# A change to a kernel

A Trainium2 kernel in raw Bass. Each change is traced through the code before it is run; then its result is given, and at the end why.

## The inputs

From the reference program:

~~~python
kernel_name = 'mk_seq_preln_d1_jaxref_r2_230921'
_drawn_inputs = setup_inputs
def setup_inputs(seed: int=0):
    np.random.seed(seed)
    _w = jnp.asarray
    def _L0_attn_setup():
        import jax, jax.numpy as jnp
        from jax import lax
        import numpy as np
        B, S, D, H = (4, 1024, 512, 16)
        HD = D // H
        EPS = 1e-08
        LN_EPS = 1e-05
        key = jax.random.key(seed)
        ks = jax.random.split(key, 8)
        sc = 1.0 / np.sqrt(D)
        return {'x': jax.random.normal(ks[0], (B, S, D), jnp.float32), 'time_mix_r': jnp.full((1, 1, D), 0.5, jnp.float32), 'time_mix_k': jnp.full((1, 1, D), 0.5, jnp.float32), 'time_mix_v': jnp.full((1, 1, D), 0.5, jnp.float32), 'W_r': jax.random.normal(ks[1], (D, D), jnp.float32) * sc, 'W_k': jax.random.normal(ks[2], (D, D), jnp.float32) * sc, 'W_v': jax.random.normal(ks[3], (D, D), jnp.float32) * sc, 'W_o': jax.random.normal(ks[4], (D, D), jnp.float32) * sc, 'time_decay': jax.random.normal(ks[5], (H, HD), jnp.float32) * 0.1 - 5.0, 'time_first': jax.random.normal(ks[6], (H, HD), jnp.float32) * 0.1, 'ln_gamma': jnp.ones((D,), jnp.float32), 'ln_beta': jnp.zeros((D,), jnp.float32)}
    _L0_attn_in = _L0_attn_setup()
    def _L0_ffn_setup():
        import jax, jax.numpy as jnp
        import numpy as np
        D_MODEL = 512
        D_FF = 1408
        N_EXPERTS = 8
        key = jax.random.key(seed)
        k_in, k1, k2, k3 = jax.random.split(key, 4)
        scale = 0.02
        inputs = jax.random.normal(k_in, (4, N_EXPERTS * 1024, D_MODEL), dtype=jnp.float32)
        w1 = jax.random.normal(k1, (N_EXPERTS, D_MODEL, D_FF), dtype=jnp.float32) * scale
        w3 = jax.random.normal(k3, (N_EXPERTS, D_MODEL, D_FF), dtype=jnp.float32) * scale
        w2 = jax.random.normal(k2, (N_EXPERTS, D_FF, D_MODEL), dtype=jnp.float32) * scale
        return {'inputs': inputs, 'w1': w1, 'w3': w3, 'w2': w2}
    _L0_ffn_in = _L0_ffn_setup()
    _d = {'L0_attn_x': _L0_attn_in['x'], 'L0_attn_time_mix_r': _L0_attn_in['time_mix_r'], 'L0_attn_time_mix_k': _L0_attn_in['time_mix_k'], 'L0_attn_time_mix_v': _L0_attn_in['time_mix_v'], 'L0_attn_W_r': _L0_attn_in['W_r'], 'L0_attn_W_k': _L0_attn_in['W_k'], 'L0_attn_W_v': _L0_attn_in['W_v'], 'L0_attn_W_o': _L0_attn_in['W_o'], 'L0_attn_time_decay': _L0_attn_in['time_decay'], 'L0_attn_time_first': _L0_attn_in['time_first'], 'L0_attn_ln_gamma': _L0_attn_in['ln_gamma'], 'L0_attn_ln_beta': _L0_attn_in['ln_beta'], 'L0_ffn_w1': _L0_ffn_in['w1'], 'L0_ffn_w3': _L0_ffn_in['w3'], 'L0_ffn_w2': _L0_ffn_in['w2']}
    _x0 = _d['L0_attn_x']
    _d['L0_attn_x'] = jax.random.normal(jax.random.fold_in(jax.random.key(seed), 1), (4, 2048, 512), dtype=_x0.dtype)
    del _x0
    return _d
def setup_inputs(seed=0):
    import zlib
    import numpy as np
    out = dict(_drawn_inputs(seed))
    spreads = {'L0_attn_time_mix_r': (0.5, 0.2),
     'L0_attn_time_mix_k': (0.5, 0.2),
     'L0_attn_time_mix_v': (0.5, 0.2),
     'L0_attn_ln_gamma': (1.0, 0.2),
     'L0_attn_ln_beta': (0.0, 0.1)}
    factors = {'L0_attn_time_decay': 31.984, 'L0_attn_time_first': 54.661}
    for name, (base, spread) in spreads.items():
        noise = np.random.default_rng([zlib.crc32(name.encode()), seed]).standard_normal(out[name].shape)
        drawn = base * np.exp(spread * noise) if base else spread * noise
        out[name] = jnp.asarray(drawn.astype(out[name].dtype))
    for name, factor in factors.items():
        out[name] = (out[name] * factor).astype(out[name].dtype)
    return out
~~~

## The kernel

This version passes the check below. Parts that the changes do not touch are left out, as marked.

~~~python
from contextlib import ExitStack
import concourse.bass as bass
from concourse import mybir
ALU = mybir.AluOpType
ACT = mybir.ActivationFunctionType
F32 = mybir.dt.float32
F32R = mybir.dt.float32r
P = 128
T = 512
EPS = 1e-8
LN_EPS = 1e-5
LOWEST = -1e38
LOG_EXP = "natural_log_exp_and_others"
KIND_K, KIND_V, KIND_R = range(3)
def known(count):
    return max(count, 0) if isinstance(count, int) else count
FREE = 4
class Step:
    def __init__(self, b, i, per_batch):
        self.b, self.i, self.per_batch = b, i, per_batch
    def nth(self, n, of, ahead=0):
        return self.b * (self.per_batch * of) + ((self.i + ahead) * of + n)
def time_mixing(nc, sem, x, mix_in, wT_in, decay_in, first_in, gamma_in, beta_in, x2):
    B, S, D = x.shape
    C = D // P
# ... lines 26 to 31 stand in the diff
        def psum(name, shape):
            return ctx.enter_context(nc.psum_tensor(name, shape, F32))
        w_hi = sb("w_hi", [P, 4, C, D], F32R)
        w_lo = sb("w_lo", [P, 4, C, D], F32R)
# ... lines 36 to 39 left out
        mixc = sb("mixc", [P, 3, C])
# ... lines 41 to 46 left out
        xin = sb("xin", [P, 2, D])
        bn_x = sb("bn_x", [P, 2, 6])
        mv_x = sb("mv_x", [P, 2, 2])
        ln_x = sb("ln_x", [P, 2])
# ... lines 51 to 57 stand in the diff
        vv = sb("vv", [P, C, T])
        sig = sb("sig", [P, C, T])
        M = sb("M", [P, 2, 1 + T])
        A = sb("A", [P, 2, T])
        E = sb("E", [P, 2, T])
        S_ = sb("S_", [P, 2, 1 + T])
# ... lines 64 to 66 left out
        logm_c = sb("logm_c", [P, C])
        acc_c = sb("acc_c", [P, C])
        rw = sb("rw", [P, C, S])
# ... lines 70 to 74 left out
        var_h = sb("var_h", [P, C])
        ln_h = sb("ln_h", [P, C])
        rstd_h = sb("rstd_h", [P, C])
# ... lines 78 to 95 stand in the diff
            sem, ("xbn", "xstat", "xlog", "xrstd", "xnormed", "x_turned", "shift_kept", "xT_made", "diff_made"))
        (mix_made, hi_made, lo_made, chunk_used, kind_summed, kind_out) = map(
            sem, ("mix_made", "hi_made", "lo_made", "chunk_used", "kind_summed", "kind_out"))
        (start_set, peak_in, peak_made, peak_kept, fade_arg, fade_made, fresh_arg, fresh_made,
         mass_made, mass_kept, log_made, logm_in, logm_made, logm_kept, gap_made) = map(
            sem, ("start_set", "peak_in", "peak_made", "peak_kept", "fade_arg", "fade_made", "fresh_arg", "fresh_made",
                  "mass_made", "mass_kept", "log_made", "logm_in", "logm_made", "logm_kept", "gap_made"))
        (keep_made, add_made, e1_made, e2_made, keep_arg, addv_made, acc_in, acc_made, acc_kept,
         e1_arg, e2_arg, add_arg, den_made, e1a_made, e2v_made, num_made, gated, den_log, den_inv, rw_made, rw_bn) = map(
            sem, ("keep_made", "add_made", "e1_made", "e2_made", "keep_arg", "addv_made", "acc_in", "acc_made", "acc_kept",
                  "e1_arg", "e2_arg", "add_arg", "den_made", "e1a_made", "e2v_made", "num_made", "gated", "den_log", "den_inv",
                  "rw_made", "rw_bn"))
        (chan_stats, head_sum, head_copied, dev_made, dev_sq, dev_sum, head_var, head_log, head_rstd,
         scale_made, shift_mul, shift_made, y_made, yhi_made, ylo_made, out_summed, x2_made) = map(
            sem, ("chan_stats", "head_sum", "head_copied", "dev_made", "dev_sq", "dev_sum", "head_var", "head_log",
                  "head_rstd", "scale_made", "shift_mul", "shift_made", "y_made", "yhi_made", "ylo_made",
                  "out_summed", "x2_made"))
        x_tiles = x.rearrange("b (n p) d -> (b n) p d", p=P)
        x2_tiles = x2.rearrange("(n p) d -> n p d", p=P)
        stage = rw[:, :, 0:D]
        def whole(program, eng):
            program(0, True, True, False)
            with eng.Fori(1, B - 1) as b:
                program(b, True, True, True)
            program(B - 1, True, False, True)
            program(B, False, False, True)
# ... lines 122 to 130 stand in the diff
            with nc.allow_non_contiguous_dma(reason="per-channel vectors, once"):
                for n, m in enumerate(mix_in):
                    sp.dma_start(mixc[:, n, :], m.rearrange("(c p) -> p c", p=P)).then_inc(const_loaded, 16)
                for tile, src in ((decay, decay_in), (bonus, first_in), (gamma, gamma_in), (beta, beta_in)):
                    sp.dma_start(tile[:], src.rearrange("(c p) -> p c", p=P)).then_inc(const_loaded, 16)
            def load_x(s, n, ahead):
                sp.wait_ge(x_turned, known(s.nth(n - 1, TT, ahead)))
                tile = x_tiles[bass.ds(s.b * (NB * TT) + ((s.i + ahead) * TT + n), 1)]
                sp.dma_start(xin[:, n % 2:n % 2 + 1, :], tile.rearrange("o p d -> p o d")).then_inc(x_loaded[n % 2], 16)
            first = Step(0, 0, NB)
            load_x(first, 0, 0)
            load_x(first, 1, 0)
            for n in range(4):
                sp.wait_ge(w_lo_made, C * n)
                sp.dma_start(stage, wT_in[n].rearrange("(c p) d -> p c d", p=P)).then_inc(w_loaded, 16)
                if n == 0:
                    load_x(first, 2, 0)
# ... lines 148 to 155 stand in the diff
                    if here and (more or i < NB - 1):
                        load_x(s, 2, 1)
                        load_x(s, 3, 1)
                    if here and (more or i < NB - 2):
                        load_x(s, 0, 2)
                        load_x(s, 1, 2)
                    if behind:
                        for n in range(TT + 2):
                            if n < TT:
                                sp.wait_ge(x2_made, known(s.nth(n - 1, TT, -NB) + FREE))
                                tile = x_tiles[bass.ds(b * (NB * TT) + ((i - NB) * TT + n), 1)]
                                sp.dma_start(xres[:, n % 2:n % 2 + 1, :],
                                             tile.rearrange("o p d -> p o d")).then_inc(xres_loaded[n % 2], 16)
                            if n >= 2:
# ... lines 170 to 179 stand in the diff
            g_.memset(ident[:], 0.0).then_inc(ident_zero, 1)
            g_.memset(same_head[:], 1.0 / HD).then_inc(ident_zero, 1)
            pool.wait_ge(ident_zero, 2)
            g_.affine_select(out=ident[:], in_=ident[:], compare_op=ALU.not_equal, fill=1.0, base=0,
                             pattern=[[-1, P]], channel_multiplier=1).then_inc(ident_made, 1)
            heads = same_head[:].rearrange("p (h k) -> p h k", k=HD)
            g_.affine_select(out=heads, in_=heads, compare_op=ALU.is_ge, fill=0.0, base=0,
                             pattern=[[-HD, P // HD], [0, HD]], channel_multiplier=1).then_inc(ident_made, 1)
            pool.wait_ge(ident_made, 2)
            g_.affine_select(out=heads, in_=heads, compare_op=ALU.is_ge, fill=0.0, base=HD - 1,
                             pattern=[[HD, P // HD], [0, HD]], channel_multiplier=-1).then_inc(ident_made, 1)
            for n in range(4):
                for c in range(C):
                    pool.wait_ge(w_hi_made, C * n + c + 1)
                    g_.tensor_tensor(w_lo[:, n, c, :], stage[:, c, :], w_hi[:, n, c, :].bitcast(F32),
# ... lines 195 to 201 stand in the diff
                pool.wait_ge(acc_made, known(s.nth(g - 1, C)))
                g_.tensor_tensor(E[:, g % 2, :], kk[:, g, :], M[:, g % 2, 1:], ALU.subtract).then_inc(fresh_arg, 1)
            def log_mass(s, g):
                pool.wait_ge(log_made, known(s.nth(g + 1, C)))
                g_.tensor_tensor(S_[:, g % 2, 1:], M[:, g % 2, 1:], S_[:, g % 2, 1:], ALU.add).then_inc(logm_made, 1)
            def weigh(s, g):
                pool.wait_ge(den_made, known(s.nth(g + 1, C)))
                pool.wait_ge(acc_kept, known(s.nth(g + 1, C)))
# ... lines 210 to 251 stand in the diff
                    mix_low(first, kind, 0, c)
            whole(program, pool)
        @block.tensor
        def _(pe):
            def turn(s, n, ahead=0):
                pe.wait_ge(xnormed, known(s.nth(n + 1, TT, ahead)))
                pe.wait_ge(xT_made, known(s.nth(n - 1, TT, ahead)))
# ... lines 259 to 261 left out
            def project(s, kind, ahead=0):
                for c in range(C):
                    pe.wait_ge(lo_made, known(s.nth(C * kind + c + 1, 3 * C, ahead)))
                    for g in range(C):
                        if c == 0:
                            pe.wait_ge(kind_out, known(s.nth(C * kind + g + 1 - C, 3 * C, ahead)))
                        cols = slice(g * P, (g + 1) * P)
                        hi, lo = w_hi[:, kind, c, cols], w_lo[:, kind, c, cols]
                        pe.matmul(acc_ps[g][:], hi, mix_hi[:, c, :], start=(c == 0), stop=False)
                        pe.matmul(acc_ps[g][:], hi, mix_lo[:, c, :], start=False, stop=False)
                        mm = pe.matmul(acc_ps[g][:], lo, mix_hi[:, c, :], start=False, stop=(c == C - 1))
# ... lines 273 to 276 left out
            def head_sums(b):
                pe.wait_ge(chan_stats, b * 1)
                pe.wait_ge(x2_made, known(Step(b, 0, NB).nth(-1, TT, -NB) + FREE))
                pe.matmul(out_ps[0][:, 0:2 * C], same_head[:], mv_rw[:].rearrange("p a c -> p (a c)"),
                          start=True, stop=True).then_inc(head_sum, 1)
# ... lines 282 to 295 stand in the diff
                mm.then_inc(out_summed, 1)
            def program(b, here, more, behind):
                for i in range(NB):
                    s = Step(b, i, NB)
                    ahead = here and (more or i < NB - 1)
# ... lines 301 to 303 left out
                    if here:
                        project(s, KIND_R)
                    if behind and i == 0:
                        head_sums(b)
# ... lines 308 to 319 stand in the diff
            for n in range(TT):
                turn(first, n)
            pe.wait_ge(w_lo_made, 4 * C)
# ... lines 323 to 326 left out
        def _(act):
            f = nc.scalar.activation
            act.preload_act_table_set(LOG_EXP)
            def copy_turned(s, n, ahead=0):
                act.wait_ge(x_turned, known(s.nth(n + 1, TT, ahead)))
                if n == 0:
                    act.wait_ge(shift_kept, known(s.nth(1, 1, ahead)))
                f(xT[:, :, 1 + n * P:1 + (n + 1) * P], tp_ps[n % 2][:], ACT.Copy).then_inc(xT_made, 1)
# ... lines 335 to 339 left out
            def mix_high(s, kind, ahead, c):
                act.wait_ge(mix_made, known(s.nth(C * kind + c + 1, 3 * C, ahead)))
                if c < C - 1:
# ... lines 343 to 349 stand in the diff
                f(kk[:, g, :], acc_ps[g][:], ACT.Copy).then_inc(kind_out, 1)
            def copy_v(s, g, ahead=0):
                act.wait_ge(kind_summed, known(s.nth(C * KIND_V + g + 1, 3 * C, ahead)))
                act.wait_ge(e2v_made, known(s.nth(g + 1, C, ahead - 1)))
                f(vv[:, g, :], acc_ps[g][:], ACT.Copy).then_inc(kind_out, 1)
            def copy_r(s, g):
                act.wait_ge(kind_summed, known(s.nth(C * KIND_R + g + 1, 3 * C)))
                act.wait_ge(gated, known(s.nth(g + 1, C, -1)))
                f(sig[:, g, :], acc_ps[g][:], ACT.Sigmoid).then_inc(kind_out, 1)
            def fade(s, g):
                act.wait_ge(fade_arg, known(s.nth(g + 1, C)))
                f(A[:, g % 2, :], A[:, g % 2, :], ACT.Exp).then_inc(fade_made, 1)
# ... lines 362 to 364 left out
            def mass_log(s, g):
                act.wait_ge(mass_kept, known(s.nth(g + 1, C)))
                f(S_[:, g % 2, 1:], S_[:, g % 2, 1:], ACT.Ln, bias=eps[:]).then_inc(log_made, 1)
            def gates(s, g):
                j, n = g % 2, known(s.nth(g + 1, C))
                act.wait_ge(logm_kept, n)
                f(S_[:, j, 1:], M[:, j, 0:T], ACT.Relu, bias=bonus[:, g:g + 1], scale=-1.0).then_inc(e1_arg, 1)
                act.wait_ge(keep_arg, n)
                f(A[:, j, :], A[:, j, :], ACT.Exp).then_inc(keep_made, 1)
# ... lines 374 to 377 left out
                f(S_[:, j, 1:], S_[:, j, 1:], ACT.Exp, scale=-1.0).then_inc(e1_made, 1)
                act.wait_ge(e2_arg, n)
                f(M[:, j, 0:T], M[:, j, 0:T], ACT.Exp, scale=-1.0).then_inc(e2_made, 1)
            def inverse(s, g):
                act.wait_ge(den_made, known(s.nth(g + 1, C)))
                f(A[:, g % 2, :], A[:, g % 2, :], ACT.Ln).then_inc(den_log, 1)
                act.wait_ge(den_log, known(s.nth(g + 1, C)))
                f(A[:, g % 2, :], A[:, g % 2, :], ACT.Exp, scale=-1.0).then_inc(den_inv, 1)
            def head_rstds(b):
                act.wait_ge(head_var, b * 1)
# ... lines 388 to 412 stand in the diff
                        if here:
                            mass_log(s, g)
                        if ahead and g < 2:
# ... lines 416 to 437 stand in the diff
                        if here and g == 1:
                            for n in range(C):
                                copy_r(s, n)
# ... lines 441 to 447 left out
            first = Step(0, 0, NB)
            for n in range(4):
                act.wait_ge(w_loaded, 16 * (n + 1))
                for c in range(C):
                    f(w_hi[:, n, c, :], stage[:, c, :], ACT.Copy).then_inc(w_hi_made, 1)
                if n == 0:
                    for pair in range(2):
                        x_rstd(first, pair)
                        copy_turned(first, 2 * pair)
                        copy_turned(first, 2 * pair + 1)
            for c in range(C):
                mix_high(first, KIND_K, 0, c)
            for g in range(C):
                copy_k(first, g)
            for c in range(C):
                mix_high(first, KIND_V, 0, c)
            whole(program, act)
        @block.vector
        def _(dve):
# ... lines 467 to 469 left out
            dve.sem_inc(x2_made, FREE)
            def x_stats(s, pair, ahead=0):
                for n in (2 * pair, 2 * pair + 1):
                    dve.wait_ge(x_loaded[n % 2], known(s.nth(n // 2 + 1, TT // 2, ahead) * 16))
                    v.bn_stats(bn_x[:, n % 2, :], xin[:, n % 2, :]).then_inc(xbn, 1)
                for n in (2 * pair, 2 * pair + 1):
                    dve.wait_ge(xbn, known(s.nth(n + 1, TT, ahead)))
                    dve.sem_inc(passed, 1)
                    ins = v.bn_aggr(mv_x[:, n % 2, :], bn_x[:, n % 2, :])
                ins.then_inc(xstat, 1)
            def x_norm(s, pair, ahead=0):
                dve.wait_ge(xrstd, known(s.nth(pair + 1, 2, ahead)))
                for n in (2 * pair, 2 * pair + 1):
                    v.tensor_scalar(xin[:, n % 2, :], xin[:, n % 2, :], mv_x[:, n % 2, 0:1], rstd_x[:, n % 2:n % 2 + 1],
                                    ALU.subtract, ALU.mult).then_inc(xnormed, 1)
            def keep_shift(s, ahead=0):
                dve.wait_ge(mix_made, known(s.nth(0, 3 * C, ahead)))
                if (s.i + ahead) % NB == 0:
                    v.memset(xT[:, :, 0:1], 0.0).then_inc(shift_kept, 1)
                else:
                    v.tensor_copy(xT[:, :, 0:1], xT[:, :, T:T + 1]).then_inc(shift_kept, 1)
            def difference(s, ahead=0):
                dve.wait_ge(xT_made, known(s.nth(TT, TT, ahead)))
                for c in range(C):
# ... lines 494 to 501 stand in the diff
                    ins = v.memset(tile[:], value)
                ins.then_inc(start_set, 1)
            def peak(s, g):
                j = g % 2
                if s.i == 0 and g == 0:
                    start_front()
                    dve.wait_ge(start_set, s.b + 1)
                dve.wait_ge(num_made, known(s.nth(g - 1, C)))
                v.tensor_copy(M[:, j, 0:1], peak_c[:, g:g + 1]).then_inc(peak_in, 1)
                dve.wait_ge(kind_out, known(s.nth(C * KIND_K + g + 1, 3 * C)))
                v.tensor_tensor_scan(M[:, j, 1:], decay[:, g:g + 1].to_broadcast([P, T]), kk[:, g, :],
                                     peak_c[:, g:g + 1], ALU.add, ALU.max).then_inc(peak_made, 1)
            def fade(s, g):
                j = g % 2
                dve.wait_ge(peak_made, known(s.nth(g + 1, C)))
                dve.wait_ge(rw_made, known(s.nth(g - 1, C)))
                v.scalar_tensor_tensor(A[:, j, :], M[:, j, 0:T], decay[:, g:g + 1], M[:, j, 1:],
                                       ALU.add, ALU.subtract).then_inc(fade_arg, 1)
                v.tensor_copy(peak_c[:, g:g + 1], M[:, j, T:T + 1]).then_inc(peak_kept, 1)
            def mass(s, g):
                j = g % 2
                dve.wait_ge(fresh_made, known(s.nth(g + 1, C)))
                v.tensor_tensor_scan(S_[:, j, 1:], A[:, j, :], E[:, j, :], mass_c[:, g:g + 1],
                                     ALU.mult, ALU.add).then_inc(mass_made, 1)
                v.tensor_copy(S_[:, j, 0:1], logm_c[:, g:g + 1]).then_inc(logm_in, 1)
                dve.wait_ge(mass_made, known(s.nth(g + 1, C)))
                v.tensor_copy(mass_c[:, g:g + 1], S_[:, j, T:T + 1]).then_inc(mass_kept, 1)
            def gap(s, g):
# ... lines 530 to 532 left out
                v.tensor_tensor(M[:, j, 0:T], S_[:, j, 0:T], kk[:, g, :], ALU.subtract).then_inc(gap_made, 1)
                v.tensor_copy(logm_c[:, g:g + 1], S_[:, j, T:T + 1]).then_inc(logm_kept, 1)
                dve.wait_ge(gap_made, known(s.nth(g + 1, C)))
                v.tensor_scalar(A[:, j, :], M[:, j, 0:T], decay[:, g:g + 1], 0.0, ALU.add, ALU.min).then_inc(keep_arg, 1)
                v.tensor_scalar(E[:, j, :], M[:, j, 0:T], decay[:, g:g + 1], 0.0, ALU.add, ALU.max).then_inc(add_arg, 1)
            def add_v(s, g):
# ... lines 539 to 541 left out
                v.tensor_tensor(E[:, j, :], E[:, j, :], vv[:, g, :], ALU.mult).then_inc(addv_made, 1)
            def accumulate(s, g):
# ... lines 544 to 547 left out
                v.tensor_tensor_scan(acc[:, j, 1:], A[:, j, :], E[:, j, :], acc_c[:, g:g + 1],
                                     ALU.mult, ALU.add).then_inc(acc_made, 1)
            def denominator(s, g):
# ... lines 551 to 553 left out
                v.scalar_tensor_tensor(A[:, j, :], M[:, j, 0:T], EPS, S_[:, j, 1:],
                                       ALU.add, ALU.add).then_inc(den_made, 1)
                v.tensor_copy(acc_c[:, g:g + 1], acc[:, j, T:T + 1]).then_inc(acc_kept, 1)
            def numerator(s, g):
                j = g % 2
                dve.wait_ge(e2v_made, known(s.nth(g + 1, C)))
# ... lines 560 to 571 stand in the diff
                dve.sem_inc(passed, 1)
                for g in range(C):
                    ins = v.bn_aggr(mv_rw[:, :, g], bn_rw[:, g].rearrange("p n k -> p (n k)"))
                ins.then_inc(chan_stats, 1)
            def head_deviation(b):
                dve.wait_ge(head_sum, b * 1)
                v.tensor_copy(mv_head[:].rearrange("p a c -> p (a c)"), out_ps[0][:, 0:2 * C]).then_inc(head_copied, 1)
                dve.wait_ge(head_copied, b * 1)
                v.tensor_tensor(dev[:], mv_rw[:, 0, :], mv_head[:, 0, :], ALU.subtract).then_inc(dev_made, 1)
                dve.wait_ge(dev_made, b * 1)
                v.tensor_tensor(dev2[:], dev[:], dev[:], ALU.mult).then_inc(dev_sq, 1)
            def head_variance(b):
                dve.wait_ge(dev_sum, b * 1)
                v.tensor_tensor(var_h[:], out_ps[0][:, 2 * C:3 * C], mv_head[:, 1, :], ALU.add).then_inc(head_var, 1)
            def head_affine(b):
                dve.wait_ge(head_rstd, b * 1)
                v.tensor_tensor(scale_h[:], rstd_h[:], gamma[:], ALU.mult).then_inc(scale_made, 1)
                dve.wait_ge(scale_made, b * 1)
                v.tensor_tensor(mean_s[:], mv_head[:, 0, :], scale_h[:], ALU.mult).then_inc(shift_mul, 1)
                dve.wait_ge(shift_mul, b * 1)
# ... lines 592 to 628 stand in the diff
                        if ahead and g < 2:
                            x_stats(s, g, 1)
                        if here:
# ... lines 632 to 644 stand in the diff
                            head_variance(b)
                        if here:
                            gap(s, g)
                        if behind and g == 1 and i == 0:
                            head_affine(b)
                            normed(s)
                        if mixing:
                            mix(s, kind, by, 3)
                        if ahead and g == 0:
# ... lines 654 to 664 stand in the diff
            v.tensor_scalar(decay[:], neg_decay[:], -1.0, None, ALU.mult)
            v.tensor_scalar(neg_bonus[:], bonus[:], -1.0, None, ALU.mult).then_inc(bonus_neg, 1)
            dve.wait_ge(bonus_neg, 1)
            first = Step(0, 0, NB)
# ... lines 669 to 672 left out
            difference(first)
            for kind in (KIND_K, KIND_V):
                for c in range(C):
                    mix(first, kind, 0, c)
            whole(program, dve)
def feed_forward(nc, sem, x2, w1, w3, w2, out, B, S):
    E, D, F = w1.shape
    C = D // P
    FC = F // P
    CAP = S // E
    N = B * CAP
# ... lines 684 to 686 left out
    R = 3
    LN_AT = (0, 1, 3, 4)
    with ExitStack() as ctx:
        def sb(name, shape, dt=F32):
            return ctx.enter_context(nc.sbuf_tensor(name, shape, dt))
# ... lines 692 to 698 left out
        w2_in = sb("w2_in", [P, 2, D])
        w2_hi = sb("w2_hi", [P, FC, D], F32R)
        w2_lo = sb("w2_lo", [P, FC, D], F32R)
# ... lines 702 to 708 left out
        gated = sb("gated2", [P, 2, T])
# ... lines 710 to 712 left out
        xres = sb("xres2", [P, 2, D])
        xout = sb("xout2", [P, 2, D])
# ... lines 715 to 718 left out
        passed = sem("passed2")
        w13_loaded, w2_loaded, xt_loaded, res_loaded, out_stored = (
            [sem(f"{name}{n}") for n in range(2)]
            for name in ("w13_loaded", "w2_loaded", "xt_loaded", "res_loaded", "out_stored"))
        (id_zero, id_made, eps_made, w13_high, w13_low, w2_high, w2_low) = map(
            sem, ("id_zero", "id_made", "eps_made", "w13_high", "w13_low", "w2_high", "w2_low"))
        (bn_done, stat_done, log_done, rstd_done, norm_done, turned, xT_high, xT_low) = map(
            sem, ("bn_done", "stat_done", "log_done", "rstd_done", "norm_done", "turned", "xT_high", "xT_low"))
        (gate_summed, up_summed, silu_made, hid_made, hid_high, hid_low, down_summed, out_made) = map(
            sem, ("gate_summed", "up_summed", "silu_made", "hid_made", "hid_high", "hid_low", "down_summed", "out_made"))
# ... lines 729 to 745 left out
        def _(sp):
            for stored in out_stored:
                sp.sem_inc(stored, 16 * FREE)
            def load_w13(e, f):
                prev = ring(f, 2)
                e, f = e + f // FC, f % FC
                sp.wait_ge(w13_low, known((e * FC + (prev + 1)) * 2))
                for n, w in enumerate((w1, w3)):
                    src = w.rearrange("e (c p) f -> e p c f", p=P)[bass.ds(e, 1), :, :, f * P:(f + 1) * P]
                    sp.dma_start(w13_in[:, f % 2, n], src.rearrange("o p c f -> (o p) c f")).then_inc(w13_loaded[f % 2], 16)
            def load_w2(e, f):
                prev = ring(f, 2)
                e, f = e + f // FC, f % FC
                sp.wait_ge(w2_low, known(e * FC + (prev + 1)))
                src = w2[bass.ds(e, 1), f * P:(f + 1) * P, :]
                sp.dma_start(w2_in[:, f % 2], src.rearrange("o p d -> (o p) d")).then_inc(w2_loaded[f % 2], 16)
            def load_xt(e, m):
                sp.wait_ge(turned, known(e * NT + (m - 1) * TB))
                sp.dma_start(xt[:, m % 2], tokens(x2, e, m * TB, TB)).then_inc(xt_loaded[m % 2], 16)
# ... lines 765 to 773 left out
            def program(e, more):
# ... lines 775 to 779 left out
                for n in range(NT + 2):
                    if n < NT:
                        sp.wait_ge(out_made, known(e * NT + (n - 1 + FREE)))
                        sp.dma_start(xres[:, n % 2:n % 2 + 1], tokens(x2, e, n)).then_inc(res_loaded[n % 2], 16)
# ... lines 784 to 792 left out
        def _(pool):
            g_ = nc.gpsimd
# ... lines 795 to 816 left out
        def _(pe):
# ... lines 818 to 826 left out
            def products(bank, w, f, cols):
                for c in range(C):
                    hi, lo = w13_hi[:, f % R, w, c, :], w13_lo[:, f % R, w, c, :]
# ... lines 830 to 833 left out
            def gate_up(e):
                pe.wait_ge(xT_low, known(e * NT + NT))
                for f in range(FC):
                    pe.wait_ge(w13_low, known((e * FC + (f + 1)) * 2))
                    for h in range(NH):
                        k = NH * f + h
                        cols = slice(h * T, (h + 1) * T)
# ... lines 841 to 845 left out
            def down(e, n):
# ... lines 847 to 850 left out
                for f in range(FC):
                    hi, lo = hid_hi[:, n % 2, f, :], hid_lo[:, n % 2, f, :]
# ... lines 853 to 923 left out
        def _(dve):
# ... lines 925 to 943 left out
            def turned_low(e, m):
                for n in range(m * TB, (m + 1) * TB):
                    cols = slice(n * P, (n + 1) * P)
# ... lines 947 to 961 left out
            def residual(e, n):
                dve.wait_ge(down_summed, known(e * NT + (n + 1 + FREE)))
                dve.wait_ge(res_loaded[n % 2], known((e * (NT // 2) + (n // 2 + 1)) * 16))
                dve.wait_ge(out_stored[n % 2], known((e * (NT // 2) + (n // 2 + FREE)) * 16))
                v.tensor_tensor(xout[:, n % 2], down_ps[n % 2][:], xres[:, n % 2], ALU.add).then_inc(out_made, 1)
# ... lines 967 to 985 left out
def kernel(**inputs):
# ... lines 987 to 996 left out
    B, S, D = x.shape
    give("x", x)
    for kind in "rkv":
        give("mix_" + kind, np.asarray(inputs["L0_attn_time_mix_" + kind]).reshape(D))
    for kind in "rkvo":
# ... lines 1002 to 1008 left out
    with ExitStack() as ctx:
        def sem(name):
            return ctx.enter_context(nc.semaphore(name))
# ... lines 1012 to 1016 left out
~~~

## The check

Each version is built for the chip and then run in the instruction-level simulator with its race detector on. The run must end, and the outputs must be finite and agree with the reference within bounds. A version can fail by a data race, a semaphore race, a deadlock, NaN or inf, wrong values, a read of memory that it has not written, or a refusal by the build. The simulator fills memory that was never written with NaN and refuses most reads of bytes that still belong to an earlier tile.

## Change 1, to the kernel above

~~~diff
--- before.py
+++ after.py
@@ -26,6 +26,7 @@
     HD = 32
     NB = S // T
     TT = T // P
+    MIX = C - 1
     with ExitStack() as ctx:
         def sb(name, shape, dt=F32):
             return ctx.enter_context(nc.sbuf_tensor(name, shape, dt))
@@ -51,7 +52,7 @@
         rstd_x = sb("rstd_x", [P, 2])
         xT = sb("xT", [P, C, 1 + T])
         xd = sb("xd", [P, C, T])
-        mixed = sb("mixed", [P, 2, T])
+        mixed = sb("mixed", [P, MIX, T])
         mix_hi = sb("mix_hi", [P, C, T], F32R)
         mix_lo = sb("mix_lo", [P, C, T], F32R)
         kk = sb("kk", [P, C, T])
@@ -78,18 +79,19 @@
         scale_h = sb("scale_h", [P, C])
         mean_s = sb("mean_s", [P, C])
         shift_h = sb("shift_h", [P, C])
-        y_hi = sb("y_hi", [P, 2, C, T // 2], F32R)
-        y_lo = sb("y_lo", [P, 2, C, T // 2], F32R)
+        y = sb("y", [P, C, T])
+        y_hi = sb("y_hi", [P, 2, C, P], F32R)
+        y_lo = sb("y_lo", [P, 2, C, P], F32R)
         xres = sb("xres", [P, 2, D])
-        xout = sb("xout", [P, 2, D])
+        xout = sb("xout", [P, 1, D])
         acc_ps = [psum(f"acc_ps{g}", [P, T]) for g in range(C)]
         tp_ps = [psum(f"tp_ps{n}", [P, C, P]) for n in range(2)]
         out_ps = [psum(f"out_ps{n}", [P, D]) for n in range(2)]
         passed = sem("passed")
         const_loaded, w_loaded = sem("const_loaded"), sem("w_loaded")
         acc_start = sem("acc_start")
-        x_loaded, xres_loaded, x2_stored = (
-            [sem(f"{name}{n}") for n in range(2)] for name in ("x_loaded", "xres_loaded", "x2_stored"))
+        x_loaded, xres_loaded = ([sem(f"{name}{n}") for n in range(2)] for name in ("x_loaded", "xres_loaded"))
+        x2_stored = sem("x2_stored")
         (ident_zero, ident_made, w_hi_made, w_lo_made, decay_exp, const_made, bonus_neg) = map(
             sem, ("ident_zero", "ident_made", "w_hi_made", "w_lo_made", "decay_exp", "const_made", "bonus_neg"))
         (xbn, xstat, xlog, xrstd, xnormed, x_turned, shift_kept, xT_made, diff_made) = map(
@@ -122,9 +124,12 @@
         def groups(s, g):
             if g > 0:
                 return s, g - 1
-            if isinstance(s.b, int) and s.b == 0 and s.i == 0:
-                return None, None
             return Step(s.b, s.i - 1, NB), C - 1
+        def gated_in(s, g):
+            return {0: ((Step(s.b, s.i - 1, NB), C - 1),), 1: (), 2: ((s, 0), (s, 1)), 3: ((s, 2),)}[g]
+        def measured_in(s, g):
+            before = Step(s.b, s.i - 1, NB)
+            return {0: ((before, 2),), 1: ((before, 3),), 2: (), 3: ((s, 0), (s, 1))}[g]
         block = ctx.enter_context(nc.Block())
         @block.sync
         def _(sp):
@@ -148,8 +153,7 @@
                     load_x(first, 3, 0)
             load_x(first, 0, 1)
             load_x(first, 1, 1)
-            for stored in x2_stored:
-                sp.sem_inc(stored, 16 * FREE)
+            sp.sem_inc(x2_stored, 16 * FREE)
             def program(b, here, more, behind):
                 for i in range(NB):
                     s = Step(b, i, NB)
@@ -170,10 +174,9 @@
                                 sp.wait_ge(x2_made, known(s.nth(n - 1, TT, -NB) + FREE))
                                 tile = x2_tiles[bass.ds(b * (NB * TT) + ((i - NB) * TT + n - 2), 1)]
                                 sp.dma_start(tile.rearrange("o p d -> p o d"),
-                                             xout[:, n % 2:n % 2 + 1, :]).then_inc(x2_stored[n % 2], 16)
+                                             xout[:]).then_inc(x2_stored, 16)
             whole(program, sp)
-            for stored in x2_stored:
-                sp.wait_ge(stored, 16 * (B * NB * TT // 2 + FREE))
+            sp.wait_ge(x2_stored, 16 * (B * NB * TT + FREE))
         @block.gpsimd
         def _(pool):
             g_ = nc.gpsimd
@@ -195,7 +198,7 @@
                                      ALU.subtract).then_inc(w_lo_made, 1)
             def mix_low(s, kind, ahead, c):
                 pool.wait_ge(hi_made, known(s.nth(C * kind + c + 1, 3 * C, ahead)))
-                g_.tensor_tensor(mix_lo[:, c, :], mixed[:, c % 2, :], mix_hi[:, c, :].bitcast(F32),
+                g_.tensor_tensor(mix_lo[:, c, :], mixed[:, c % MIX, :], mix_hi[:, c, :].bitcast(F32),
                                  ALU.subtract).then_inc(lo_made, 1)
             def fresh_argument(s, g):
                 pool.wait_ge(peak_made, known(s.nth(g + 1, C)))
@@ -210,42 +213,53 @@
                 g_.tensor_tensor(S_[:, g % 2, 1:], S_[:, g % 2, 1:], acc[:, g % 2, 0:T], ALU.mult).then_inc(e1a_made, 1)
                 g_.tensor_tensor(M[:, g % 2, 0:T], M[:, g % 2, 0:T], vv[:, g, :], ALU.mult).then_inc(e2v_made, 1)
             def gate(s, g):
+                rows = slice(s.i % NB * T, (s.i % NB + 1) * T)
                 pool.wait_ge(kind_out, known(s.nth(C * KIND_R + g + 1, 3 * C)))
-                pool.wait_ge(den_inv, known(s.nth(g + 1, C)))
-                g_.tensor_tensor(A[:, g % 2, :], A[:, g % 2, :], sig[:, g, :], ALU.mult).then_inc(gated, 1)
-            def y_low(s):
-                for h in range(2):
-                    pool.wait_ge(yhi_made, known(s.nth(h + 1, 2, -NB)))
-                    g_.tensor_tensor(y_lo[:, h], rw[:, :, s.i * T + h * T // 2:s.i * T + (h + 1) * T // 2],
-                                     y_hi[:, h].bitcast(F32), ALU.subtract).then_inc(ylo_made, 1)
+                pool.wait_ge(rw_made, known(s.nth(g + 1, C)))
+                g_.tensor_tensor(rw[:, g, rows], rw[:, g, rows], sig[:, g, :], ALU.mult).then_inc(gated, 1)
+            def y_low(s, n):
+                pool.wait_ge(yhi_made, known(s.nth(n + 1, TT, -NB)))
+                g_.tensor_tensor(y_lo[:, n % 2], y[:, :, n * P:(n + 1) * P], y_hi[:, n % 2].bitcast(F32),
+                                 ALU.subtract).then_inc(ylo_made, 1)
             def program(b, here, more, behind):
                 for i in range(NB):
                     s = Step(b, i, NB)
                     ahead = here and (more or i < NB - 1)
                     for g in range(C):
                         sb_, gb = groups(s, g)
-                        back = sb_ is not None and (here or (i == 0 and g == 0))
+                        before = behind if i == 0 else here
+                        back = here if g > 0 else before
                         kind, by = {0: (KIND_R, 0), 1: (None, 0), 2: (KIND_K, 1), 3: (KIND_V, 1)}[g]
                         mixing = kind is not None and (ahead if by else here)
+                        gates_now = [pn for pn in gated_in(s, g) if (here if pn[0] is s else before)]
                         if here:
                             fresh_argument(s, g)
+                        if behind and i > 0 and g == 3:
+                            y_low(s, 2)
+                            y_low(s, 3)
+                        if mixing and g != 2:
+                            mix_low(s, kind, by, 0)
+                        for p, n in gates_now[:-1]:
+                            gate(p, n)
                         if back:
                             weigh(sb_, gb)
-                        if mixing:
-                            mix_low(s, kind, by, 0)
                         if here:
                             log_mass(s, g)
                         if mixing:
+                            if g == 2:
+                                mix_low(s, kind, by, 0)
                             mix_low(s, kind, by, 1)
-                        if behind and g == 1 and i == 0:
-                            y_low(s)
-                        if back:
-                            gate(sb_, gb)
+                        if behind and i > 0 and g == 1:
+                            y_low(s, 0)
+                            y_low(s, 1)
+                        for p, n in gates_now[-1:]:
+                            gate(p, n)
                         if mixing:
                             mix_low(s, kind, by, 2)
                             mix_low(s, kind, by, 3)
-                        if behind and g == 0 and i > 0:
-                            y_low(s)
+                        if behind and i == 0 and g >= 2:
+                            y_low(s, 2 * g - 4)
+                            y_low(s, 2 * g - 3)
             first = Step(0, 0, NB)
             for kind in (KIND_K, KIND_V):
                 for c in range(C):
@@ -282,14 +296,12 @@
                 pe.wait_ge(dev_sq, b * 1)
                 pe.matmul(out_ps[0][:, 2 * C:3 * C], same_head[:], dev2[:], start=True, stop=True).then_inc(dev_sum, 1)
             def out_product(s, n):
-                h, t = divmod(n, 2)
                 if n == 0:
                     pe.wait_ge(head_var, s.b * 1)
-                pe.wait_ge(ylo_made, known(s.nth(h + 1, 2, -NB)))
+                pe.wait_ge(ylo_made, known(s.nth(n + 1, TT, -NB)))
                 pe.wait_ge(x2_made, known(s.nth(n - 1, TT, -NB) + FREE))
-                cols = slice(t * P, (t + 1) * P)
                 for g in range(C):
-                    hi, lo = y_hi[:, h, g, cols], y_lo[:, h, g, cols]
+                    hi, lo = y_hi[:, n % 2, g, :], y_lo[:, n % 2, g, :]
                     pe.matmul(out_ps[n % 2][:], hi, w_hi[:, 3, g, :], start=(g == 0), stop=False)
                     pe.matmul(out_ps[n % 2][:], hi, w_lo[:, 3, g, :], start=False, stop=False)
                     mm = pe.matmul(out_ps[n % 2][:], lo, w_hi[:, 3, g, :], start=False, stop=(g == C - 1))
@@ -308,12 +320,22 @@
                     if ahead:
                         turn(s, 2, 1)
                         turn(s, 3, 1)
-                    if behind:
-                        for n in range(TT):
-                            out_product(s, n)
+                    if behind and i > 0:
+                        out_product(s, 0)
+                        out_product(s, 1)
                     if ahead:
                         project(s, KIND_K, 1)
+                    if behind and i == 0:
+                        out_product(s, 0)
+                        out_product(s, 1)
+                    if behind and i > 0:
+                        out_product(s, 2)
+                        out_product(s, 3)
+                    if ahead:
                         project(s, KIND_V, 1)
+                    if behind and i == 0:
+                        out_product(s, 2)
+                        out_product(s, 3)
             first = Step(0, 0, NB)
             pe.sem_inc(out_summed, FREE)
             pe.wait_ge(ident_made, 3)
@@ -343,7 +365,7 @@
                     act.wait_ge(chunk_used, known(s.nth((C - 1) * (kind - 1) + c + 1, 3 * (C - 1), ahead)))
                 else:
                     act.wait_ge(kind_summed, known(s.nth(C * kind, 3 * C, ahead)))
-                f(mix_hi[:, c, :], mixed[:, c % 2, :], ACT.Copy).then_inc(hi_made, 1)
+                f(mix_hi[:, c, :], mixed[:, c % MIX, :], ACT.Copy).then_inc(hi_made, 1)
             def copy_k(s, g, ahead=0):
                 act.wait_ge(kind_summed, known(s.nth(C * KIND_K + g + 1, 3 * C, ahead)))
                 act.wait_ge(gap_made, known(s.nth(g + 1, C, ahead - 1)))
@@ -388,25 +410,24 @@
                 f(ln_h[:], var_h[:], ACT.Ln, bias=ln_eps[:]).then_inc(head_log, 1)
                 act.wait_ge(head_log, b * 1)
                 f(rstd_h[:], ln_h[:], ACT.Exp, scale=-0.5).then_inc(head_rstd, 1)
-            def y_high(s):
+            def y_high(s, n):
                 act.wait_ge(y_made, known(s.nth(C, C, -NB)))
-                for h in range(2):
-                    act.wait_ge(out_summed, known(s.nth(2 * h + 2, TT, -NB - 1) + FREE))
-                    f(y_hi[:, h], rw[:, :, s.i * T + h * T // 2:s.i * T + (h + 1) * T // 2],
-                      ACT.Copy).then_inc(yhi_made, 1)
+                act.wait_ge(out_summed, known(s.nth(n - 1, TT, -NB) + FREE))
+                f(y_hi[:, n % 2], y[:, :, n * P:(n + 1) * P], ACT.Copy).then_inc(yhi_made, 1)
             def program(b, here, more, behind):
                 for i in range(NB):
                     s = Step(b, i, NB)
                     ahead = here and (more or i < NB - 1)
                     for g in range(C):
                         sb_, gb = groups(s, g)
-                        back = sb_ is not None and (here or (i == 0 and g == 0))
+                        before = behind if i == 0 else here
+                        back = here if g > 0 else before
                         kind, by = {0: (KIND_R, 0), 1: (None, 0), 2: (KIND_K, 1), 3: (KIND_V, 1)}[g]
                         mixing = kind is not None and (ahead if by else here)
                         if here:
                             fade(s, g)
                             fresh(s, g)
-                        if mixing:
+                        if mixing and g != 2:
                             mix_high(s, kind, by, 0)
                         if back:
                             inverse(sb_, gb)
@@ -416,22 +437,24 @@
                             x_rstd(s, g, 1)
                         if behind and g == 1 and i == 0:
                             head_rstds(b)
-                            y_high(s)
-                        if behind and g == 0 and i > 0:
-                            y_high(s)
+                        if behind and (i, g) == (0, 2) or behind and i > 0 and g == 0:
+                            y_high(s, 0)
+                            y_high(s, 1)
                         if mixing:
+                            if g == 2:
+                                mix_high(s, kind, by, 0)
                             mix_high(s, kind, by, 1)
                             mix_high(s, kind, by, 2)
-                        if ahead and g == 1:
-                            copy_turned(s, 0, 1)
-                            copy_turned(s, 1, 1)
                         if here:
                             gates(s, g)
+                        if behind and (i, g) == (0, 3) or behind and i > 0 and g == 2:
+                            y_high(s, 2)
+                            y_high(s, 3)
                         if mixing:
                             mix_high(s, kind, by, 3)
-                        if ahead and g == 1:
-                            copy_turned(s, 2, 1)
-                            copy_turned(s, 3, 1)
+                        if ahead and g < 2:
+                            copy_turned(s, 2 * g, 1)
+                            copy_turned(s, 2 * g + 1, 1)
                         if here and g == 0:
                             for n in range(C):
                                 copy_v(s, n)
@@ -494,8 +517,9 @@
                     v.tensor_tensor(xd[:, c, :], xT[:, c, 1:], xT[:, c, 0:T], ALU.subtract).then_inc(diff_made, 1)
             def mix(s, kind, ahead, c):
                 dve.wait_ge(diff_made, known(s.nth(c + 1, C, ahead)))
-                dve.wait_ge(lo_made, known(s.nth(C * kind + c - 1, 3 * C, ahead)))
-                v.scalar_tensor_tensor(mixed[:, c % 2, :], xd[:, c, :], mixc[:, kind, c:c + 1], xT[:, c, 0:T],
+                if c % MIX == 0:
+                    dve.wait_ge(lo_made, known(s.nth(C * kind + c // MIX, 3 * C, ahead)))
+                v.scalar_tensor_tensor(mixed[:, c % MIX, :], xd[:, c, :], mixc[:, kind, c:c + 1], xT[:, c, 0:T],
                                        ALU.mult, ALU.add).then_inc(mix_made, 1)
             def start_front():
                 for tile, value in ((peak_c, LOWEST), (logm_c, LOWEST), (mass_c, 1.0)):
@@ -560,12 +584,13 @@
                 v.tensor_tensor(S_[:, j, 1:], S_[:, j, 1:], M[:, j, 0:T], ALU.add).then_inc(num_made, 1)
             def result(s, g):
                 j, rows = g % 2, slice(s.i % NB * T, (s.i % NB + 1) * T)
+                dve.wait_ge(den_inv, known(s.nth(g + 1, C)))
+                dve.wait_ge(num_made, known(s.nth(g + 1, C)))
+                dve.wait_ge(y_made, known(s.nth(g + 1, C, -NB)))
+                v.tensor_tensor(rw[:, g, rows], S_[:, j, 1:], A[:, j, :], ALU.mult).then_inc(rw_made, 1)
+            def measure(s, g):
+                rows = slice(s.i % NB * T, (s.i % NB + 1) * T)
                 dve.wait_ge(gated, known(s.nth(g + 1, C)))
-                dve.wait_ge(num_made, known(s.nth(g + 1, C)))
-                if g == 0:
-                    dve.wait_ge(ylo_made, known(s.nth(2, 2, -NB)))
-                v.tensor_tensor(rw[:, g, rows], S_[:, j, 1:], A[:, j, :], ALU.mult).then_inc(rw_made, 1)
-                dve.wait_ge(rw_made, known(s.nth(g + 1, C)))
                 v.bn_stats(bn_rw[:, g, s.i % NB, :], rw[:, g, rows]).then_inc(rw_bn, 1)
             def channel_stats(b):
                 dve.wait_ge(rw_bn, b * (NB * C))
@@ -592,37 +617,39 @@
                 v.tensor_tensor(shift_h[:], beta[:], mean_s[:], ALU.subtract).then_inc(shift_made, 1)
                 dve.wait_ge(shift_made, b * 1)
             def normed(s):
+                dve.wait_ge(ylo_made, known(s.nth(TT, TT, -NB - 1)))
                 for g in range(C):
-                    part = rw[:, g, s.i * T:(s.i + 1) * T]
-                    v.tensor_scalar(part, part, scale_h[:, g:g + 1], shift_h[:, g:g + 1],
+                    v.tensor_scalar(y[:, g, :], rw[:, g, s.i * T:(s.i + 1) * T], scale_h[:, g:g + 1], shift_h[:, g:g + 1],
                                     ALU.mult, ALU.add).then_inc(y_made, 1)
             def residual(s, n):
                 dve.wait_ge(xres_loaded[n % 2], known(s.nth(n // 2 + 1, TT // 2, -NB) * 16))
-                dve.wait_ge(x2_stored[n % 2], known((s.nth(n // 2, TT // 2, -NB) + FREE) * 16))
+                dve.wait_ge(x2_stored, known((s.nth(n, TT, -NB) + FREE) * 16))
                 dve.wait_ge(out_summed, known(s.nth(n + 1, TT, -NB) + FREE))
-                v.tensor_tensor(xout[:, n % 2, :], out_ps[n % 2][:], xres[:, n % 2, :], ALU.add).then_inc(x2_made, 1)
+                v.tensor_tensor(xout[:, 0, :], out_ps[n % 2][:], xres[:, n % 2, :], ALU.add).then_inc(x2_made, 1)
             def program(b, here, more, behind):
                 for i in range(NB):
                     s = Step(b, i, NB)
                     ahead = here and (more or i < NB - 1)
                     for g in range(C):
                         sb_, gb = groups(s, g)
-                        back = sb_ is not None and (here or (i == 0 and g == 0))
+                        before = behind if i == 0 else here
+                        back = here if g > 0 else before
                         kind, by = {0: (KIND_R, 0), 1: (None, 0), 2: (KIND_K, 1), 3: (KIND_V, 1)}[g]
                         mixing = kind is not None and (ahead if by else here)
-                        if behind and g == 0 and i > 0:
-                            normed(s)
                         if here:
                             peak(s, g)
                         if back:
                             add_v(sb_, gb)
                         if here:
                             fade(s, g)
+                        for p, n in measured_in(s, g):
+                            if (here if p is s else before):
+                                measure(p, n)
+                        if behind and g == 1 and i == 0:
+                            channel_stats(b)
                         if back:
                             accumulate(sb_, gb)
-                        if ahead and g == 2:
-                            difference(s, 1)
-                        if mixing:
+                        if mixing and g != 2:
                             mix(s, kind, by, 0)
                         if back:
                             denominator(sb_, gb)
@@ -632,13 +659,22 @@
                             mass(s, g)
                         if behind and g == 1 and i == 0:
                             head_deviation(b)
+                        if behind and g == 0 and i > 0:
+                            normed(s)
+                        if ahead and g == 2:
+                            difference(s, 1)
+                            mix(s, kind, by, 0)
                         if mixing:
                             mix(s, kind, by, 1)
                             mix(s, kind, by, 2)
                         if ahead and g < 2:
                             x_norm(s, g, 1)
-                        if behind and g >= 2:
+                        if behind and i > 0 and g >= 2:
                             residual(s, 2 * g - 4)
+                        if behind and (i, g) == (0, 3):
+                            residual(s, 0)
+                        if behind and (i, g) == (1, 0):
+                            residual(Step(b, 0, NB), 2)
                         if back:
                             numerator(sb_, gb)
                         if behind and g == 1 and i == 0:
@@ -654,11 +690,13 @@
                             keep_shift(s, 1)
                         if back:
                             result(sb_, gb)
-                        if behind and g >= 2:
+                        if behind and i > 0 and g >= 2:
                             residual(s, 2 * g - 3)
+                        if behind and (i, g) == (0, 3):
+                            residual(s, 1)
+                        if behind and (i, g) == (1, 0):
+                            residual(Step(b, 0, NB), 3)
                         if i == 0 and g == 0:
-                            if behind:
-                                channel_stats(b)
                             v.memset(acc_c[:], 0.0).then_inc(acc_start, 1)
                             dve.wait_ge(acc_start, b + 1)
             dve.wait_ge(decay_exp, 1)
~~~

### Trace

**1. Hunks in order.**
- `MIX = C - 1` = 3; `mixed` goes from 2 slots to 3.
- New `y` [P,4,512]; `y_hi`/`y_lo` become two 128-column slots; `xout` has one slot; `x2_stored` is one semaphore.
- `groups` loses its None case; `gated_in` and `measured_in` are new.
- SP seeds, signals and finally waits on the single `x2_stored`.
- Pool: `mixed[c % MIX]`; `gate` now multiplies `rw` in place; `y_low(s, n)` is per 128 columns; new order.
- PE: `out_product` goes by token tile, placed differently for i = 0 and i > 0.
- ACT: `y_high(s, n)`; `copy_turned` is split over g = 0, 1; K's `mix_high` 0 comes later.
- DVE: `mix` wait, `result`, `measure`, `normed`, `residual`, and the placement of `channel_stats`, `difference` and residuals.

**2. Space and shapes.** Per partition: `mixed` +2048 bytes, `y` +8192, `y_hi` and `y_lo` -4096 each, `xout` -2048. The net is 0. `y[:, :, n*P:(n+1)*P]` and `y_hi[:, n % 2]` are both [128,4,128]. Pool touches only SBUF. `xout[:]` is [P,1,D], matching the rearranged tile.

**3. Three slots of `mixed`.** At c = 0 the wait is `lo_made >= 4*kind`, so every low part of the earlier kind is done and slots 0, 1, 2 are free. c = 1, 2 need nothing further. At c = 3, slot 0 is reused after `4*kind + 1`, the low of c = 0. ACT's read is covered because `mix_low` waits `hi_made`. In the Pool order, `mix_low` 0 always precedes the last gate, so DVE's c = 3 never depends on something behind that gate.

**4. One `xout` slot.** DVE seeds `x2_made` with 4, SP seeds `x2_stored` with 64. For batch 1, i = 0: residual 0 waits 64; residual 1 waits 80, store 0 complete. SP at n = 2 waits `x2_made >= 1 + 4`, met by residual 0, loads xres 2 into slot 0 and issues store 0. At n = 3 it needs residual 1, at n = 5 residual 3. Can two stores share the semaphore in flight, which the Trainium skill's DMA page warns against? Store 1 follows residual 1, which waited for store 0's full increment, so only one is ever outstanding. The last wait is 16*(64 + 4), equal to all increments.

**5. `result`, `gate`, `measure`.** `result` waits `den_inv`, `num_made` and `y_made` (g+1, one batch earlier), then writes `rw`. `gate` waits `rw_made` and `kind_out` for R; `measure` waits `gated`. A and S_ are now free at `rw_made`: DVE `fade` waits `rw_made` for g-2 before rewriting its slot. `sig` is rewritten by `copy_r` only after the previous step's `gated`. First trip: does `rw` still hold `stage`? PE waits `w_lo_made` 4*C before projecting, and `peak` waits `kind_out` from that, so staging reads are over.

**6. Coverage of groups.** Gates: (s,0),(s,1) at g = 2, (s,2) at g = 3, (s,3) at the next g = 0. Measures: (s,0),(s,1) at g = 3, then 2 and 3 in the next step's g = 0 and 1. At i = 0 `before` is `behind`, so program(0) skips them and program(B) runs them. `channel_stats` at (0,1) follows `measure(before, 3)`, with `rw_bn` = 16b. Rows for i = -1 use -1 % 4 = 3. For b = 1 in a register, the `y_made` wait is 16 - 20 + 4 = 0, not negative.

**7. Can the gates deadlock?** Pool at g = 2 issues `gate(s,0)`, `weigh(s,1)`, `log_mass`, `mix_low` 0 and 1, then `gate(s,1)`. That waits for `result(s,1)` at the end of DVE's g = 2, which needs `weigh(s,1)`, `log_mass` and `mix_low` 0, all earlier on Pool. At g = 0 `gate(before,3)` stands likewise. `copy_r` is at ACT g = 1, ahead of the first gate.

**8. `y`, `y_hi`, `y_lo`.** `normed` waits for all four `ylo_made` of the step before (b = 1, i = 0: 16 - 20 + 4 = 0). `y_low` waits `yhi_made`, so ACT's reads of `y` are covered as well. `y_high(n)` waits `out_summed >= nth(n-1) + 4`: product n-2 has finished with this slot of both halves. `normed` reads `rw` after all gates of the batch, and next-batch `result` of the same rows waits `y_made`.

**9. Output chain, i = 0.** `y_high` 0, 1 at ACT (0,2); `y_low` 0, 1 at Pool (0,2); products 0, 1 after project K, needing R's copies from ACT g = 1. DVE (0,3) takes residuals 0 and 1. `y_high` 2, 3 at (0,3) need products 0 and 1 only. Products 2, 3 need residuals 0 and 1; residuals 2, 3 come at (1,0). Does `normed` at (1,0) stop them? It needs `ylo_made` for 2, 3, which need neither residual 2 nor 3. `y_high(1)` at (1,0) needs product 3, needing only residual 1. No cycle.

**10. Output chain, i > 0.** `normed` and `y_high` 0, 1 at g = 0, `y_low` at g = 1, products 0, 1 before project K. Residuals 0, 1 at g = 2, `y_high` 2, 3 at ACT g = 2, `y_low` 2, 3 first thing in Pool g = 3, products 2, 3 before project V, residuals at g = 3. V's mix chunks depend on project K, which needs products 0, 1 only. It runs.

**11. SP across steps.** SP remains in step 0 until residual 3 at DVE (1,0). The next `load_x(s, 2, 1)` and tile 3 feed `x_stats` at DVE (1,1); step 2's tiles 0, 1 were loaded in step 0. No wait closes on itself.

**12. Earlier `copy_turned`.** At ACT g = 0 it waits `x_turned` and `shift_kept`. `keep_shift` waits all 12 mixes, so `xT` is no longer read. `copy_v` comes after it and project R needs `copy_v`; hence turns 0 and 1 must precede project R on PE. Lines 301 to 303 are left out, so that position is not shown; nothing printed contradicts it. `keep_shift` needs no `copy_v` of this step.

**13. PSUM.** `head_sums` reuses bank 0 after `x2_made` shows the last even residual; `out_product(0)` waits `head_var`. Product n waits for residual n-2. Bank sharing stays ordered even though `channel_stats` moved to (0,1), since PE merely waits `chan_stats` longer.

**14. Weighing.** No race, unwritten read or cycle appears. The riskiest new access is the single `xout` slot, closed by `dve.wait_ge(x2_stored, known((s.nth(n, TT, -NB) + FREE) * 16))`; the tightest ordering is `copy_turned` at g = 0, resting partly on unprinted lines. The forecast is a pass.

Verdict before the run: it passes the check (chance of passing: 86 in 100).

### Result

The version failed with a data race.

~~~text
RaceCondition: Single-core race (core 0)
WRITE(logm_c) without proper synchronization with prior op WRITE(logm_c) which is DVE instruction #440, but this WRITE is only synchronized with DVE instructions through #439.
Prior Instruction I-8398 : DVE TensorCopy out=[dt.float32@logm_c_set+3:[[4, 128], [1, 1]]] in=[dt.float32@S__set+1025:[[1026, 128], [1, 1]]]  update:S[logm_kept]++1
Current Instruction I-8415 : DVE Memset out=[dt.float32@logm_c_set:[[4, 128], [1, 4]]] mode=Const constant=4271273625 
~~~

## Trying a fix

The message names two DVE writes of `logm_c`: the prior one, DVE #440, is the `logm_kept` copy in `gap`, at offset 3, thus group 3; the current one is the LOWEST `memset` in `start_front`. DVE is known complete only through #439, matching `gap`'s wait on `gap_made`, whose producer is the line before that copy. Before the change, `result` for group 2 ran after `gap` for group 3 and waited for its own `rw_made`, which also covered the copy. The change replaced that wait with `gated` in `measure`, after the next `peak`. The remaining `num_made` wait counts a numerator placed before `gap`. The repair must order the reset after all 16 copies per earlier batch; waiting on `logm_kept` before `start_front` does exactly that. `acc_c`'s reset stays covered by `result`'s `num_made`.

~~~diff
--- before.py
+++ after.py
@@ -529,4 +529,5 @@
                 j = g % 2
                 if s.i == 0 and g == 0:
+                    dve.wait_ge(logm_kept, known(s.nth(0, C)))
                     start_front()
                     dve.wait_ge(start_set, s.b + 1)
~~~

At batch b the wait asks for 16b copies, all issued earlier on DVE, so it orders the reset after them and cannot close a cycle; at batch 0 it asks for 0. The `peak_c` and `mass_c` resets are covered too, since their last copies precede that one. No space is added. The remaining risk is a second fault in the reordered output chain or in left-out waits, which the early stop may have hidden; a pass is expected. Chance of passing: 83 in 100.

The patched version passed the check.

The run confirms the order of the `logm_c` reset after the last copies: this race is gone, no other showed, and the reordered output chain ran to the end. The wait cures the fault and asks for nothing issued after the last of those copies; the change stays whole, and only an overlap of the three resets with those copies is given up. The patched version was not run on a chip.

## Why change 1 failed

The rule, from the message, is that two writes of the same bytes by DVE also need a proven completion of the first: program order on DVE's queue is not taken as enough, and a wait on an older semaphore proves only the instructions up to its producer. Before the change, the line `dve.wait_ge(rw_made, known(s.nth(g + 1, C)))` gave that proof by the way.

A chip is likely unharmed: the Trainium skill's VectorE page describes a drain after each op, says that this drain is no fence for data, and measured that one intervening op removes a stale read; several full-width DVE ops lie between here. That measurement is of a read after a write, so the step to this write after a write is inferred, and neither version was run on a chip.

The trace in hindsight. Step 5 missed the fault by an omission. It said "`result` waits `den_inv`, `num_made` and `y_made`", and checked A, S_, `sig` and `stage`, but did not list the removed `rw_made` wait or what it ordered besides the `bn_stats` read. No step visited `start_front`, so step 14's "No race" was unsupported, and the run shows it false. Step 10 puts `y_low` 2 and 3 "first thing in Pool g = 3", but where `here` is true `fresh_argument` comes before them; this did not decide the run.

The printed code was enough: the diff shows the minus line in `result`, and `start_front` lists `(logm_c, LOWEST)`. Walking DVE from `gap(s, 3)` through `result(s, 2)` to the next batch's `peak` finds no wait that reaches the copy.

Among the counts that hold on recount are the zero net space, 16 - 20 + 4 = 0, and the final 16*(64 + 4). The patched version ran with the output chain of steps 9 and 10 as the change had it.

To carry over. When a change removes a wait, list every earlier write that it also proved complete, follow each to the next read or overwrite of its bytes, including resets at the batch boundary, and look for another wait that covers it.
